# A change to a kernel

A Trainium2 kernel in raw Bass. Each change is traced through the code before it is run; then its result is given, and at the end why.

## The inputs

The reference program's inputs, by name, type and shape:

~~~text
x: float32 [16, 512, 256]
adj: float32 [512, 512]
L0_gnn_Wq: float32 [256, 256]
L0_gnn_Wk: float32 [256, 256]
L0_gnn_Wv: float32 [256, 256]
L1_gnn_weight: float32 [256, 256]
L1_gnn_bias: float32 [256]
L2_gnn_w3_w: float32 [256, 512]
L2_gnn_w3_b: float32 [256]
L2_gnn_u3_w: float32 [256, 256]
L2_gnn_u3_b: float32 [256]
L2_gnn_w4_w: float32 [256, 512]
L2_gnn_w4_b: float32 [256]
L2_gnn_w5_w: float32 [256, 512]
L2_gnn_w5_b: float32 [256]
L2_gnn_u5_w: float32 [256, 256]
L2_gnn_u5_b: float32 [256]
L3_gnn_Wq: float32 [256, 256]
L3_gnn_bq: float32 [256]
L3_gnn_Wk: float32 [256, 256]
L3_gnn_bk: float32 [256]
L3_gnn_Wv: float32 [256, 256]
L3_gnn_bv: float32 [256]
L3_gnn_Wo: float32 [256, 256]
L3_gnn_bo: float32 [256]
~~~

## The kernel

This version passes the check below. Parts that the changes do not touch are left out, as marked.

~~~python
import numpy as np
from contextlib import ExitStack
import concourse.bass as bass
from concourse import mybir
F32 = mybir.dt.float32
F32R = mybir.dt.float32r
ALU = mybir.AluOpType
ACT = mybir.ActivationFunctionType
AX = mybir.AxisListType
P = 128
STEPS = 3
HEADS = 8
EPS = 1e-5
NEG = 1.0e9
def gnn_stack(nc, x, x_t, adj, wq0, wk0, wv0, w1, b1, w3, bw3, u3, bu3, w4, bw4, w5, bw5, u5, bu5,
              wq, bq, wk, bk, wv, bv, wo, bo, out):
    B, N, D = x.shape
    NT = N // P
    DT = D // P
# ... lines 20 to 23 left out
    RING = 8
# ... lines 25 to 29 left out
    with ExitStack() as ctx:
# ... lines 31 to 38 left out
        W = {n: sb(f"W_{n}", [P, 2, DT, D], F32R) for n in wnames}
        ident = sb("ident", [P, P])
        ones1 = sb("ones1", [P, 1])
# ... lines 42 to 45 left out
        dinv = sb("dinv", [P, NT])
# ... lines 47 to 57 left out
        rnorm = sb("rnorm", [P, NT])
# ... lines 59 to 62 left out
        ra = sb("ra", [P, 8 * UNIT], F32R)
# ... lines 64 to 76 left out
        AB0 = rview(2, DT, N)
# ... lines 78 to 82 left out
        X3T = rview(7, DT, N)
        SC = fview(0, RING, N)
        X4 = fview(RING * N, NT, D)
        LATER = (RING + 2) * N
        REL = fview(LATER, NT, N)
# ... lines 88 to 91 left out
        XIN = fview(LATER + 2 * DT * N, NT, D)
        XT = fview(LATER + 3 * DT * N, DT, N)
# ... lines 94 to 100 stand in the diff
        def natural(b):
            return ps[:, b:b + 2, :].rearrange("p b (t d) -> p (b t) d", d=D)
        def half(c):
            return slice(2 * c, 2 * c + 2)
# ... lines 105 to 120 left out
        s_ps = sem("gram_ps"); rel_f = sem("rel_masked"); rel_h = sem("rel_h"); rel_l = sem("rel_l")
        sq_f = sem("rel_squared"); ssq_ps = sem("ssq_ps"); ssq_c = sem("ssq_copied"); rn_r = sem("rnorm_ready")
        sq_s = sem("squares_summed")
        u_ps = sem("u_ps"); u_h = sem("u_h"); u_l = sem("u_l"); o_ps = sem("o_ps")
# ... lines 125 to 128 left out
        t_ps = sem("t_ps"); t_h = sem("t_h"); t_l = sem("t_l"); o1_ps = sem("o1_ps")
# ... lines 130 to 136 left out
        x3_r = sem("x3_ready"); xc_r = sem("x3_plus_const")
        x3_ps = sem("x3T_ps"); x3_h = sem("x3T_h"); x3_l = sem("x3T_l")
        qk_ps = sem("qk_ps"); qk_h = sem("qk_h"); qk_l = sem("qk_l")
        vv_ps = sem("v_ps"); vv_r = sem("v_ready")
# ... lines 141 to 144 left out
        pv = sem("pv_done")
        ot_h = sem("ot_h"); ot_l = sem("ot_l"); yo_ps = sem("attn_out_ps")
        x4a = sem("x4_summed"); x4_r = sem("x4_ready")
        c_g = sem("dve_chain_g"); c_t = sem("dve_chain_t"); c_o = sem("dve_chain_o")
        gates = {"dve": sem("dve_gate"), "pool": sem("pool_gate"), "sp": sem("sp_gate")}
        def settle(eng, who):
            eng.sem_inc(gates[who], 1)
# ... lines 152 to 154 left out
        stq0, st1 = [xn[:, 0, 2 * k:2 * k + 2, :] for k in range(2)]
        sto = xn[:, 1, 0:2, :]
# ... lines 157 to 169 stand in the diff
                return ap.rearrange("(t p) d -> p t d", p=P)
            sp.dma_start(adj_n[:, :, :], rows(adj)).then_inc(adj_in, 16)
            for dst, src in ((stk0, wk0), (stq0, wq0), (stv0, wv0)):
                sp.dma_start(dst, rows(src)).then_inc(w0_in, 16)
            sp.dma_start(XT, xtv[0]).then_inc(xt_in, 16)
            for group, loads in ((w2_in, ((st4, w4), (st3, w3), (st5, w5), (stu3, u3), (stu5, u5))),
                                 (w3_in, ((stq, wq), (st1, w1), (stkk, wk), (stvv, wv), (sto, wo)))):
                for dst, src in loads:
                    sp.dma_start(dst, rows(src)).then_inc(group, 16)
                if group is w2_in:
                    sp.dma_start(XIN, xv[0]).then_inc(x_in, 16)
            with nc.allow_non_contiguous_dma("a few words of bias"):
                for k, src in ((BW3, bw3), (BU3, bu3), (BW4, bw4), (BW5, bw5), (BU5, bu5), (BQ, bq), (BK, bk), (BV, bv)):
                    sp.dma_start(cols[:, k, :], src.rearrange("(t p) -> p t", p=P)).then_inc(w3_in, 16)
            sp.dma_start(b1row[:, :], b1.rearrange("(a d) -> a d", a=1).broadcast_to((P, D))).then_inc(w3_in, 16)
            sp.dma_start(crow[:, :], bo.rearrange("(a d) -> a d", a=1).broadcast_to((P, D))).then_inc(w3_in, 16)
            def body(i, t, o):
                if i is not None:
                    sp.wait_ge(xT_l, i + 1)
                    settle(sp, "sp")
                    sp.dma_start(XT, xtv[(i + 1) % B]).then_inc(xt_in, 16)
                if t is not None:
                    for n in range(HEADS):
                        gr, slot = n // 4, n % 4
# ... lines 194 to 200 stand in the diff
                        r = slot * HD
                        for c, parts in enumerate((slice(0, 3, 2), slice(1, 4, 2), slice(0, 4, 3), slice(1, 3, 1))):
                            sp.dma_start(f32(STK[c * HD:(c + 1) * HD, slot, :, :]),
                                         f32(SRC[r:r + HD, 1 - gr, parts, :])).then_inc(stk[slot], 16)
                if o is not None:
                    sp.wait_ge(x4_r, o + 1)
                    settle(sp, "sp")
                    sp.dma_start(ov[o], X4).then_inc(out_done, 16)
                if i is not None:
# ... lines 210 to 216 stand in the diff
        @block.gpsimd
        def _(gp):
# ... lines 219 to 221 left out
            nc.gpsimd.memset(ones1[:, :], 1.0).then_inc(s_pool, 1)
            gp.wait_ge(s_pool, consts + 4)
            nc.gpsimd.affine_select(out=ident[:, :], in_=ident[:, :], compare_op=ALU.not_equal, fill=1.0,
                                    base=0, pattern=[[-1, P]], channel_multiplier=1).then_inc(s_pool, 1)
            gp.wait_ge(s_dve, deg + 1)
            nc.gpsimd.tensor_tensor(dtmp[:, 2, :], dtmp[:, 1, :], mhalf[:, 0:NT], ALU.pow).then_inc(s_pool, 1)
            def xT_lo(b):
                gp.wait_ge(xT_h, b + 1)
                nc.gpsimd.tensor_tensor(HTS[:, L], XT, f32(HTS[:, H]), ALU.subtract).then_inc(xT_l, 1)
            xT_lo(0)
            gp.wait_ge(w3_in, 16 * W3_LOADS)
            nc.gpsimd.tensor_scalar(stq, stq, float(HD) ** -0.5, 1.0, ALU.mult, ALU.mult).then_inc(s_pool, 1)
            for k, name in enumerate(DIRECT):
                gp.wait_ge(s_act, wd_h + k + 1)
                nc.gpsimd.tensor_tensor(W[name][:, L], direct[name], f32(W[name][:, H]),
                                        ALU.subtract).then_inc(s_pool, 1)
            gp.wait_ge(s_pool, wd_l + ND)
            gp.wait_ge(s_pe, crow_ps + 1)
            nc.gpsimd.tensor_scalar(mask[:, :, :], adj_n[:, :, :], -1.0, NEG, ALU.add, ALU.mult).then_inc(s_pool, 1)
            def split_x(i):
                gp.wait_ge(x_in, 16 * i + 16)
                if not (isinstance(i, int) and i == 0):
                    gp.wait_ge(a_ps, i * 6)
                settle(gp, "pool")
                nc.gpsimd.tensor_scalar(XNS[:, H], XIN, 1.0, 1.0, ALU.mult, ALU.mult).then_inc(xs_h, 1)
                gp.wait_ge(xs_h, i + 1)
                nc.gpsimd.tensor_tensor(XNS[:, L], XIN, f32(XNS[:, H]), ALU.subtract).then_inc(xs_l, 1)
            def rstd_of(k, b):
                for c in range(2):
                    gp.wait_ge(ln_v[k], b * 2 + (c + 1))
                    nc.gpsimd.tensor_tensor(rstd[:, k, half(c)], veps[:, k, half(c)], mhalf[:, 0:2],
                                            ALU.pow).then_inc(ln_r[k], 1)
            def probabilities(b, k):
                gp.wait_ge(ex, b * TILES + (2 * k + 2))
                nc.gpsimd.tensor_tensor(rsum[:, 2 * k:2 * k + 2], esum[:, 2 * k:2 * k + 2], mhalf[:, 4:6],
                                        ALU.pow).then_inc(rs_r, 1)
                gp.wait_ge(rs_r, b * CHUNKS + (k + 1))
                settle(gp, "pool")
                for u in range(2):
                    g = (2 * k + u) % RING
# ... lines 262 to 272 stand in the diff
                ins.then_inc(signal, 1)
            def body(i, t, o):
                if o is not None:
                    probabilities(o, 15)
                if t is not None:
                    rstd_of(2, t)
                if i is not None:
                    split_x(i)
                    squares(i)
                    gp.wait_ge(ssq_c, i + 1)
                    nc.gpsimd.tensor_tensor(rnorm[:, :], ssq[:, :], mhalf[:, 0:NT], ALU.pow).then_inc(rn_r, 1)
                    rstd_of(0, i)
                    gp.wait_ge(x1_r, i + 1)
                    add_row(xg, b1row, xb_r)
                if t is not None:
                    probabilities(t, 0)
                if i is not None:
                    rstd_of(1, i)
                if t is not None:
                    for k in range(1, 6):
                        probabilities(t, k)
                if o is not None:
                    rstd_of(3, o)
                if t is not None:
                    for k in range(6, 15):
                        if k >= 10 and k < 10 + NT:
                            if k == 10:
                                gp.wait_ge(x3_ps, t * 2 + 2)
                                if o is not None:
                                    gp.wait_ge(out_done, o * 16 + 16)
                                if isinstance(t, int) and t == 0:
                                    gp.wait_ge(s_dve, biases + 1)
                            ins = nc.gpsimd.tensor_tensor(X4[:, k - 10], x3[:, k - 10], crow[:, :], ALU.add)
                            if k == 9 + NT:
                                ins.then_inc(xc_r, 1)
                        probabilities(t, k)
                        if k == 13 and i is not None:
# ... lines 310 to 316 stand in the diff
            def xT_hi(b):
                act.wait_ge(xt_in, 16 * b + 16)
# ... lines 319 to 322 left out
            for k, name in enumerate(VIA_PSUM):
# ... lines 324 to 326 left out
                copy(W[name][:, H], ps[:, WT_BANK[k], :].rearrange("p (a b) -> p a b", a=DT)).then_inc(s_act, 1)
            act.wait_ge(s_dve, adjT_l + NT)
            nc.scalar.activation(REL, f32(adjT[:, L]), ACT.Abs, accum_out=inexact[:, 0:1]).then_inc(s_act, 1)
            act.wait_ge(w3_in, 16 * W3_LOADS)
            for name in DIRECT:
                if name == "wq":
                    act.wait_ge(s_pool, wq_s + 1)
                copy(W[name][:, H], direct[name]).then_inc(s_act, 1)
            def body(i, t, o):
# ... lines 336 to 342 left out
                def exponentials(b, k):
                    for s in (2 * k, 2 * k + 1):
                        act.wait_ge(ttr, b * TILES + (s + 1))
                        nc.scalar.activation(SC[:, s % RING], SC[:, s % RING], ACT.Exp, bias=nmax[:, s:s + 1],
                                             scale=-1.0, accum_out=esum[:, s:s + 1]).then_inc(ex, 1)
# ... lines 348 to 350 left out
                def tiles_hi(dst, b, ready, signal):
                    for d in range(DT):
                        act.wait_ge(ready, i * 2 + (d + 1))
                        copy(dst[:, H, d], ps[:, b + d]).then_inc(signal, 1)
                def y_hi(d):
                    act.wait_ge(y_ps, i * 2 + (d + 1))
                    copy(AB0[:, H, d], ps[:, 2 + d]).then_inc(y_h, 1)
                def rel_hi(c):
                    act.wait_ge(rel_f, i * 2 + (c + 1))
                    copy(RELH[:, half(c)], REL[:, half(c)]).then_inc(rel_h, 1)
                def qk_hi(k):
                    act.wait_ge(qk_ps, t * 4 + (k + 1))
                    if isinstance(t, int) and t == 0:
                        act.wait_ge(s_dve, biases + 1)
                    nc.scalar.activation(SRC[:, 1 - k // 2, 2 * (k % 2)], ps[:, QK_BANK[k]], ACT.Identity,
                                         bias=cols[:, (BQ, BK)[k % 2], k // 2:k // 2 + 1]).then_inc(qk_h, 1)
# ... lines 367 to 372 left out
                    prob_copy(o, 14, 0)
                if i is not None:
# ... lines 375 to 381 stand in the diff
                if o is not None:
                    prob_copy(o, 15, 1)
                if t is not None:
                    for d in range(DT):
                        act.wait_ge(x3_ps, t * 2 + (d + 1))
                        copy(X3T[:, H, d], ps[:, 4 + d]).then_inc(x3_h, 1)
                if i is not None:
                    rel_hi(1)
# ... lines 390 to 414 stand in the diff
                        copy(XNS[:, H, half(c)], xg[:, half(c)]).then_inc(xn_h, 1)
                    for d in range(DT):
                        act.wait_ge(hT_ps, i * 2 + (d + 1))
                        copy(hT[:, d], ps[:, 2 + d]).then_inc(h_c, 1)
# ... lines 419 to 427 stand in the diff
                        for d in range(DT):
# ... lines 429 to 438 stand in the diff
                        for d in range(DT):
                            act.wait_ge(r_ps, m + (d + 1))
                            nc.scalar.activation(tr[:, d], ps[:, 2 + d], ACT.Tanh, bias=cols[:, BR, d:d + 1],
# ... lines 442 to 448 stand in the diff
                    if i is not None:
                        for d in range(DT):
                            act.wait_ge(z_ps, m + (d + 1))
                            nc.scalar.activation(tz[:, d], ps[:, 2 + d], ACT.Tanh, bias=cols[:, BZ, d:d + 1],
                                                 scale=0.5).then_inc(z_t, 1)
                        if j == STEPS - 1:
# ... lines 455 to 463 stand in the diff
                            act.wait_ge(v_ps, m + (d + 1))
                            nc.scalar.activation(thv[:, d], ps[:, d], ACT.Tanh,
                                                 bias=cols[:, BH, d:d + 1]).then_inc(v_t, 1)
                    if t is not None:
                        prob_copy(t, A, 0)
                    if i is not None and j < STEPS - 1:
# ... lines 470 to 475 stand in the diff
                        prob_copy(t, B_, 0)
                    if i is not None and j < STEPS - 1:
                        for c in range(2):
                            act.wait_ge(tp_ps, m + (c + 1))
# ... lines 480 to 486 stand in the diff
            steps = [0]
            def prep(ins):
# ... lines 489 to 496 left out
            for s in range(NT):
                dve.wait_ge(s_act, adjT_h + s + 1)
                TT(adjT[:, L, s], ps[:, s, :], f32(adjT[:, H, s]), ALU.subtract).then_inc(s_dve, 1)
# ... lines 500 to 504 left out
            TT(st3[:, :, 0:D], st3[:, :, 0:D], st4[:, :, 0:D], ALU.subtract).then_inc(s_dve, 1)
            TT(st5[:, :, 0:D], st5[:, :, 0:D], st5[:, :, D:2 * D], ALU.add).then_inc(s_dve, 1)
            TS(stu5, stu5, 0.5, None, ALU.mult).then_inc(s_dve, 1)
# ... lines 508 to 534 left out
            def body(i, t, o):
# ... lines 536 to 538 left out
                def mark(which, ins):
                    count[which] += 1
                    ins.then_inc(chains[which][0], 1)
                    return count[which]
                def after(which, n):
                    s, b, per = chains[which]
                    dve.wait_ge(s, b * per + n)
                def stats_of(which, x, k, c):
                    for s in (2 * c, 2 * c + 1):
                        ins = nc.vector.bn_stats(stats[:, k, s, :], x[:, s, :])
                    return mark(which, ins)
                def aggregate(which, k, c, n):
                    after(which, n)
                    settle(dve, "dve")
                    for s in (2 * c, 2 * c + 1):
                        ins = nc.vector.bn_aggr(mv[:, k, s, :], stats[:, k, s, :])
                    return mark(which, ins)
                def variance(which, k, c, n):
                    after(which, n)
                    TS(veps[:, k, half(c)], mv[:, k, half(c), 1], EPS, None, ALU.add).then_inc(ln_v[k], 1)
                def normalize(dst, x, k, c, b, signal=None):
                    dve.wait_ge(ln_r[k], b * 2 + (c + 1))
                    for s in (2 * c, 2 * c + 1):
# ... lines 562 to 575 stand in the diff
                def out_lo(b, gr):
                    dve.wait_ge(ot_h, b * 2 + (gr + 1))
                    TT(OT[:, L, gr], ps[:, O_BANK, :], f32(OT[:, H, gr]), ALU.subtract).then_inc(ot_l, 1)
                def masked(k):
                    if k == 0 and isinstance(t, int) and t == 0:
                        dve.wait_ge(s_pool, mask_r + 1)
                    for u in range(2):
                        s = 2 * k + u
                        dve.wait_ge(sc_ps, t * TILES + (s + 1))
                        settle(dve, "dve")
                        nc.vector.tensor_tensor_reduce(
                            out=SC[:, s % RING], in0=ps[:, 4 + u], in1=mask[:, 2 * (k % 8 // 4) + u], scale=-1.0,
                            scalar=3.0e38, op0=ALU.add, op1=ALU.min, accum_out=nmax[:, s:s + 1]).then_inc(ttr, 1)
                def rel_of(c):
                    dve.wait_ge(s_ps, i * 2 + (c + 1))
                    TT(REL[:, half(c)], pair(2 * c), adj_n[:, half(c)], ALU.mult).then_inc(rel_f, 1)
                def rel_lo(c):
                    dve.wait_ge(rel_h, i * 2 + (c + 1))
                    TT(RELL[:, half(c)], REL[:, half(c)], f32(RELH[:, half(c)]), ALU.subtract).then_inc(rel_l, 1)
                def qk_lo(k):
                    dve.wait_ge(qk_h, t * 4 + (k + 1))
                    STT(SRC[:, 1 - k // 2, 2 * (k % 2) + L], ps[:, QK_BANK[k]],
                        cols[:, (BQ, BK)[k % 2], k // 2:k // 2 + 1], f32(SRC[:, 1 - k // 2, 2 * (k % 2)]),
                        ALU.add, ALU.subtract).then_inc(qk_l, 1)
# ... lines 600 to 616 left out
                if t is not None:
                    if o is not None:
                        dve.wait_ge(xc_r, o + 1)
# ... lines 620 to 631 left out
                if i is not None:
                    tile_lo(UB, 0, 0, u_h, i * 2 + 1, u_l)
                    tile_lo(UB, 0, 1, u_h, i * 2 + 2, u_l)
# ... lines 635 to 637 left out
                if i is not None:
                    dve.wait_ge(ssq_ps, i + 1)
                    nc.vector.tensor_copy(ssq[:, :], ps[:, 0, 0:NT]).then_inc(ssq_c, 1)
# ... lines 641 to 657 stand in the diff
                        n = mark("g", TT(rsd[:, half(c)], rstd[:, 0, half(c)], dinv[:, half(c)], ALU.mult))
                        after("g", n)
                        for s in (2 * c, 2 * c + 1):
                            ins = TS(XS[:, s], xg[:, s], mv[:, 0, s, 0:1], rsd[:, s:s + 1], ALU.subtract, ALU.mult)
                        ins.then_inc(x1s_f, 1)
                    for c in range(2):
                        dve.wait_ge(x1s_h, i * 2 + (c + 1))
# ... lines 665 to 689 stand in the diff
                    for c in range(2):
# ... lines 691 to 701 stand in the diff
                for j in range(STEPS):
                    A, B_, C, E = [4 * (j + 1) + k for k in range(4)]
                    if o is not None and j == 1:
                        normalize(X4, X4, 3, 0, o)
                        normalize(X4, X4, 3, 1, o, x4_r)
                    if i is not None:
                        m = i * 6 + 2 * j
                        for d in range(DT):
                            tile_lo(AB0, 0, d, a_h, m + (d + 1), a_l)
# ... lines 711 to 718 stand in the diff
                    if i is not None:
                        for d in range(DT):
                            dve.wait_ge(r_t, m + (d + 1))
                            after("g", mark("g", STT(tr[:, d], tr[:, d], 1.0, hT[:, d], ALU.add, ALU.mult)))
# ... lines 723 to 736 stand in the diff
                            after("g", mark("g", TT(thv[:, d], thv[:, d], hT[:, d], ALU.subtract)))
                            dve.wait_ge(z_t, m + (d + 1))
                            after("g", mark("g", STT(tz[:, d], tz[:, d], 1.0, thv[:, d], ALU.add, ALU.mult)))
                            STT(hT[:, d], tz[:, d], 0.5, hT[:, d], ALU.mult, ALU.add).then_inc(h_f, 1)
                        if j < STEPS - 1:
                            for d in range(DT):
                                dve.wait_ge(hT_h, m + (2 + d + 1))
                                TT(HTS[:, L, d], hT[:, d], f32(HTS[:, H, d]), ALU.subtract).then_inc(hT_l, 1)
                            for c in range(2):
# ... lines 746 to 754 stand in the diff
            def mm3(dst, w_h, w_l, m_h, m_l, first, last, again=False):
                mm(dst, w_h, m_h, start=first, stop=False, skip_group_check=again)
                mm(dst, w_l, m_h, start=False, stop=False, skip_group_check=again)
                return mm(dst, w_h, m_l, start=False, stop=last, skip_group_check=again)
# ... lines 759 to 762 left out
            def natural_tiles(b, src, w, c, signal):
                for s in (2 * c, 2 * c + 1):
                    cols_s = slice(s * P, (s + 1) * P)
                    for d in range(DT):
                        ins = mm3(natural(b)[:, s], src[:, H, d, cols_s], src[:, L, d, cols_s], w[:, H, d], w[:, L, d],
                                  d == 0, d == DT - 1)
                if signal is not None:
                    ins.then_inc(signal, 1)
                return ins
# ... lines 772 to 817 left out
            mm(ps[0:1, 4, 0:1], inexact[:, 1:2], ones1[:, :], start=True, stop=True).then_inc(s_pe, 1)
# ... lines 819 to 824 left out
            def body(i, t, o):
                first = isinstance(i, int) and i == 0
                def score(k):
                    slot = k % 4
                    if k % 8 < 4:
# ... lines 830 to 837 stand in the diff
                        q = 2 * (k % 8 // 4) + u
                        mm(ps[:, 4 + u, :], STK[:, slot, 0, q * P:(q + 1) * P], STK[:, slot, 1, :],
                           start=True, stop=True).then_inc(sc_ps, 1)
                def back(b, k, c):
                    if c == 0:
                        pe.wait_ge(nrm, b * TILES + (2 * k + 2))
                    if k == 0 and c == 0:
                        pe.wait_ge(vv_r, b + 1)
                    else:
                        pe.wait_ge(pt_c, b * TILES + (2 * k + c))
                    dst = ps[:, PT_BANK, :].rearrange("p (a b) -> p a b", a=2)
                    for a in range(2):
                        for u in range(2):
                            kt = 2 * c + a
                            ins = nc.tensor.transpose(dst[:, a, u * P:(u + 1) * P],
                                                      SC[:, (2 * k + u) % RING, kt * P:(kt + 1) * P], ident[:, :])
                    ins.then_inc(pt_ps, 1)
                def values(b, m):
                    gr, hf = m // 2, m % 2
                    pe.wait_ge(pt_c, b * TILES + 8 * (m + 1))
                    if m == 2:
                        pe.wait_ge(ot_l, b * 2 + 1)
# ... lines 860 to 911 left out
                if i is not None:
                    pe.wait_ge(xs_l, i + 1)
                    for s in range(NT):
                        if s % 2 == 0:
                            pe.wait_ge(rel_l, i * 2 + (s // 2 + 1))
                        for q in range(DT):
# ... lines 918 to 920 left out
                            if s == NT - 1:
# ... lines 922 to 929 stand in the diff
                    ins.then_inc(qk_ps, 1)
                if t is not None:
                    pe.wait_ge(x3_l, t * 2 + 2)
                    if isinstance(t, int) and t == 0:
                        pe.wait_ge(s_pool, wd_l + ND)
# ... lines 935 to 956 stand in the diff
                if t is not None:
                    score(0)
                if i is not None:
                    if first:
                        pe.wait_ge(s_pool, wd_l + ND)
                    for d in range(DT):
                        pe.wait_ge(t_l, i * 2 + (d + 1))
                        for s in range(NT):
                            c = slice(s * P, (s + 1) * P)
                            ins = mm3(natural(2)[:, s], AB0[:, H, d, c], AB0[:, L, d, c],
                                      W["w1"][:, H, d], W["w1"][:, L, d], d == 0 and s % 2 == 0, d == DT - 1, True)
                            if d == DT - 1 and s % 2 == 1:
# ... lines 969 to 980 stand in the diff
                            pe.wait_ge(x2_r, i * 2 + (s // 2 + 1))
                        for d in range(DT):
                            ins = nc.tensor.transpose(ps[:, 2 + d, s * P:(s + 1) * P], xg[:, s, d * P:(d + 1) * P],
# ... lines 984 to 986 left out
                def u3_of(j):
                    if j > 0:
                        pe.wait_ge(z_t, i * 6 + 2 * j)
                    for d in range(DT):
                        pe.wait_ge(hT_l, i * 6 + (2 * j + d + 1))
                        for q in range(DT):
                            block_of(2, W["u3"], HTS, q, d, d == 0, False)
                for j in range(STEPS):
                    Z, D_, A, B_, C, E = [4 * j + k for k in range(2, 8)]
                    if i is not None:
# ... lines 997 to 1023 stand in the diff
                            for q in range(DT):
# ... lines 1025 to 1041 stand in the diff
                            for q in range(DT):
                                ins = block_of(0, W["u5"], AB1, q, d, False, d == DT - 1)
                                if d == DT - 1:
# ... lines 1045 to 1055 stand in the diff
                        if i is not None:
                            pe.wait_ge(h_f, m + (d + 1))
                            for s in range(NT):
                                ins = nc.tensor.transpose(natural(0)[:, s, d * P:(d + 1) * P],
                                                          hT[:, d, s * P:(s + 1) * P], ident[:, :])
                                if d == DT - 1 and s % 2 == 1:
# ... lines 1062 to 1068 stand in the diff
        "L3_gnn_Wq", "L3_gnn_bq", "L3_gnn_Wk", "L3_gnn_bk", "L3_gnn_Wv", "L3_gnn_bv", "L3_gnn_Wo", "L3_gnn_bo"]
def kernel(**inputs):
# ... lines 1071 to 1075 left out
    for name in _INS:
        a = np.ascontiguousarray(laid.get(name, inputs.get(name)))
        arrays[f"in_{name}"] = a
        args.append(nc.dram_tensor(f"in_{name}", a.shape, mybir.dt.from_np(a.dtype), kind="ExternalInput").ap())
    shape = tuple(inputs["x"].shape)
    args.append(nc.dram_tensor("out_0", shape, F32, kind="ExternalOutput").ap())
# ... lines 1082 to 1084 left out
~~~

## The check

Each version is built for the chip and then run in the instruction-level simulator with its race detector on. The run must end, and the outputs must be finite and agree with the reference within bounds. A version can fail by a data race, a semaphore race, a deadlock, NaN or inf, wrong values, a read of memory that it has not written, or a refusal by the build. The simulator fills memory that was never written with NaN and refuses most reads of bytes that still belong to an earlier tile.

## Change 1, to the kernel above

~~~diff
--- before.py
+++ after.py
@@ -94,7 +94,7 @@
         xg, x3 = xn[:, 0], xn[:, 1]
         ps = ctx.enter_context(nc.psum_tensor("ps", [P, 8, N], F32))
         PT_BANK, O_BANK = 6, 7
-        QK_BANK = (6, 7, 6, 7)
+        QK_BANK = (6, 7, 0, 1)
         CHAIN_G, CHAIN_T, CHAIN_O = 2 * 6 + 2 + 8 * STEPS, 4, 4
         def pair(b):
             return ps[:, b:b + 2, :]
@@ -157,13 +157,9 @@
         stq, stkk, stvv = [mask[:, k, :].rearrange("p (a b) -> p a b", a=DT) for k in range(3)]
         direct = {"w1": st1, "wk": stkk, "wv": stvv, "wo": sto, "wq": stq}
         bvb = mask[:, 3, 0:DT * P].rearrange("p (a b) -> p a b", a=DT)
-        def passes(eng, body):
-            body(0, None, None)
-            body(1, 0, None)
-            with eng.Fori(0, B - 2) as it:
-                body(it + 2, it + 1, it)
-            body(None, B - 1, B - 2)
-            body(None, None, B - 1)
+        def passes(body):
+            for k in range(B + 2):
+                body(*[b if 0 <= b < B else None for b in (k, k - 1, k - 2)])
         @block.sync
         def _(sp):
             def rows(ap):
@@ -194,7 +190,7 @@
                         if slot == 0:
                             sp.wait_ge(qk_l, t * 4 + (2 * gr + 2))
                         if n == 2:
-                            sp.wait_ge(vv_ps, t + 1)
+                            sp.wait_ge(qk_ps, t * 4 + 4)
                         if gr == 1:
                             sp.wait_ge(sc_ps, t * TILES + (2 * (4 + slot) + 2))
                         settle(sp, "sp")
@@ -210,7 +206,7 @@
                     sp.wait_ge(h_f, i * 6 + 6)
                     settle(sp, "sp")
                     sp.dma_start(XIN, xv[(i + 1) % B]).then_inc(x_in, 16)
-            passes(sp, body)
+            passes(body)
             sp.wait_ge(x_in, 16 * (B + 1))
             sp.wait_ge(xt_in, 16 * (B + 1))
             sp.wait_ge(out_done, 16 * B)
@@ -262,11 +258,9 @@
                     nc.gpsimd.tensor_scalar(SC[:, g], SC[:, g], rsum[:, 2 * k + u:2 * k + u + 1], 1.0,
                                             ALU.mult, ALU.mult).then_inc(nrm, 1)
             def squares(i):
-                gp.wait_ge(sq_f, i + 1)
-                for s in range(1, NT):
-                    nc.gpsimd.tensor_tensor(REL[:, 0], REL[:, 0], REL[:, s], ALU.add).then_inc(sq_s, 1)
-                    if s < NT - 1:
-                        gp.wait_ge(sq_s, i * (NT - 1) + s)
+                for c in range(2):
+                    gp.wait_ge(sq_f, i * 2 + (c + 1))
+                    nc.gpsimd.tensor_tensor(REL[:, 2 * c], REL[:, 2 * c], REL[:, 2 * c + 1], ALU.add).then_inc(sq_s, 1)
             def add_row(x, row, signal):
                 for s in range(NT):
                     ins = nc.gpsimd.tensor_tensor(x[:, s], x[:, s], row[:, :], ALU.add)
@@ -310,7 +304,7 @@
                             xT_lo(i + 1)
                 elif i is not None:
                     xT_lo(i + 1)
-            passes(gp, body)
+            passes(body)
         @block.scalar
         def _(act):
             copy = nc.scalar.copy
@@ -375,7 +369,6 @@
                     y_hi(1)
                 if o is not None:
                     prob_copy(o, 14, 1)
-                    exponentials(o, 15)
                     prob_copy(o, 15, 0)
                 if i is not None:
                     rel_hi(0)
@@ -390,25 +383,28 @@
                 if o is not None:
                     out_hi(o, 1)
                 if i is not None:
-                    act.wait_ge(rel_l, i * 2 + 2)
-                    nc.scalar.activation(REL[:, :, :], REL[:, :, :], ACT.Square).then_inc(sq_f, 1)
+                    for c in range(2):
+                        act.wait_ge(rel_l, i * 2 + (c + 1))
+                        nc.scalar.activation(REL[:, half(c)], REL[:, half(c)], ACT.Square).then_inc(sq_f, 1)
                     tiles_hi(UB, 0, u_ps, u_h)
                 if t is not None:
-                    for k in range(4):
-                        qk_hi(k)
+                    qk_hi(0)
+                    qk_hi(1)
                 if i is not None:
                     for c in range(2):
                         act.wait_ge(x1s_f, i * 2 + (c + 1))
                         copy(XNS[:, H, half(c)], XS[:, half(c)]).then_inc(x1s_h, 1)
-                if i is not None:
-                    tiles_hi(AB0, 0, t_ps, t_h)
-                if t is not None:
-                    exponentials(t, 0)
+                if t is not None:
                     act.wait_ge(vv_ps, t + 1)
                     copy(vf[:, :, :], natural(6)).then_inc(vv_r, 1)
+                if i is not None:
+                    tiles_hi(AB0, 0, t_ps, t_h)
+                if t is not None:
+                    exponentials(t, 0)
+                    qk_hi(2)
+                    qk_hi(3)
                     prob_copy(t, 0, 0)
                     prob_copy(t, 0, 1)
-                    exponentials(t, 1)
                 if i is not None:
                     for c in range(2):
                         act.wait_ge(x2_r, i * 2 + (c + 1))
@@ -419,9 +415,13 @@
                     for d in range(DT):
                         act.wait_ge(h_c, i * 2 + (d + 1))
                         copy(HTS[:, H, d], hT[:, d]).then_inc(hT_h, 1)
+                if t is not None:
+                    exponentials(t, 1)
                 for j in range(STEPS):
                     Z, D_, A, B_, C, E = [4 * j + k for k in range(2, 8)]
                     m = None if i is None else i * 6 + 2 * j
+                    if t is not None and j == 1:
+                        exponentials(t, Z)
                     if t is not None and j > 0:
                         exponentials(t, D_)
                     if i is not None:
@@ -429,10 +429,9 @@
                             act.wait_ge(a_ps, m + (d + 1))
                             copy(AB0[:, H, d], ps[:, d]).then_inc(a_h, 1)
                     if t is not None and j == 0:
+                        exponentials(t, 2)
                         prob_copy(t, 1, 0)
-                        exponentials(t, 2)
                         prob_copy(t, 1, 1)
-                        exponentials(t, 3)
                     if t is not None and j == 2:
                         out_hi(t, 0)
                     if i is not None:
@@ -442,7 +441,7 @@
                                                  scale=0.5).then_inc(r_t, 1)
                     if t is not None:
                         prob_copy(t, Z, 0)
-                        exponentials(t, A)
+                        exponentials(t, D_ if j == 0 else A)
                         if j > 0:
                             exponentials(t, B_)
                         prob_copy(t, Z, 1)
@@ -455,9 +454,9 @@
                             xT_hi(i + 1)
                     if t is not None:
                         if j == 0:
-                            exponentials(t, B_)
+                            exponentials(t, A)
                         prob_copy(t, D_, 0)
-                        exponentials(t, C)
+                        exponentials(t, B_ if j == 0 else C)
                         prob_copy(t, D_, 1)
                     if i is not None:
                         for d in range(DT):
@@ -470,6 +469,8 @@
                         h_hi(0)
                     if t is not None:
                         prob_copy(t, A, 1)
+                        if j == STEPS - 1:
+                            exponentials(t, E)
                     if i is not None and j < STEPS - 1:
                         h_hi(1)
                     if t is not None:
@@ -480,7 +481,7 @@
                             copy(XNS[:, H, half(c)], natural(0)[:, half(c)]).then_inc(xn_h, 1)
                     if t is not None:
                         prob_copy(t, B_, 1)
-            passes(act, body)
+            passes(body)
         @block.vector
         def _(dve):
             TT, STT, TS = nc.vector.tensor_tensor, nc.vector.scalar_tensor_tensor, nc.vector.tensor_scalar
@@ -562,14 +563,13 @@
                         ins = TS(dst[:, s], x[:, s], mv[:, k, s, 0:1], rstd[:, k, s:s + 1], ALU.subtract, ALU.mult)
                     if signal is not None:
                         ins.then_inc(signal, 1)
-                def statistics(which, x, k, sums):
-                    marks = []
+                def sums_and_statistics(k, ready, scale, x):
                     for c in range(2):
-                        after(which, sums[c])
-                        marks.append(stats_of(which, x, k, c))
-                    marks = [aggregate(which, k, c, marks[c]) for c in range(2)]
-                    for c in range(2):
-                        variance(which, k, c, marks[c])
+                        dve.wait_ge(ready, i * 2 + (c + 1))
+                        for s in (2 * c, 2 * c + 1):
+                            ins = STT(xg[:, s], natural(2)[:, s], scale[:, s:s + 1], x[:, s], ALU.mult, ALU.add)
+                        after("g", mark("g", ins))
+                        variance("g", k, c, aggregate("g", k, c, stats_of("g", xg, k, c)))
                 def tile_lo(dst, b, d, ready, value, signal):
                     dve.wait_ge(ready, value)
                     TT(dst[:, L, d], ps[:, b + d], f32(dst[:, H, d]), ALU.subtract).then_inc(signal, 1)
@@ -641,17 +641,7 @@
                     dve.wait_ge(rn_r, i + 1)
                     if first:
                         dve.wait_ge(s_pool, wd_l + ND)
-                    sums = []
-                    for c in range(2):
-                        dve.wait_ge(o_ps, i * 2 + (c + 1))
-                        for s in (2 * c, 2 * c + 1):
-                            ins = STT(xg[:, s], natural(2)[:, s], rnorm[:, s:s + 1], XIN[:, s], ALU.mult, ALU.add)
-                        sums.append(mark("g", ins))
-                    statistics("g", xg, 0, sums)
-                if o is not None:
-                    dve.wait_ge(yo_ps, o * 2 + 2)
-                    dve.wait_ge(xc_r, o + 1)
-                    TT(X4, natural(4), X4, ALU.add).then_inc(x4a, 1)
+                    sums_and_statistics(0, o_ps, rnorm, XIN)
                 if i is not None:
                     for c in range(2):
                         dve.wait_ge(ln_r[0], i * 2 + (c + 1))
@@ -665,25 +655,21 @@
                         TT(XNS[:, L, half(c)], XS[:, half(c)], f32(XNS[:, H, half(c)]), ALU.subtract).then_inc(x1s_l, 1)
                     normalize(xg, xg, 0, 0, i)
                     normalize(xg, xg, 0, 1, i, x1_r)
+                if o is not None:
+                    dve.wait_ge(yo_ps, o * 2 + 2)
+                    dve.wait_ge(xc_r, o + 1)
+                    TT(X4, natural(4), X4, ALU.add).then_inc(x4a, 1)
+                if i is not None:
                     tile_lo(AB0, 0, 0, t_h, i * 2 + 1, t_l)
+                    tile_lo(AB0, 0, 1, t_h, i * 2 + 2, t_l)
+                if t is not None:
+                    masked(0)
+                if i is not None:
+                    dve.wait_ge(xb_r, i + 1)
+                    sums_and_statistics(1, o1_ps, dinv, xg)
                 if t is not None:
                     qk_lo(2)
-                if i is not None:
-                    tile_lo(AB0, 0, 1, t_h, i * 2 + 2, t_l)
-                if t is not None:
                     qk_lo(3)
-                    masked(0)
-                if i is not None:
-                    dve.wait_ge(xb_r, i + 1)
-                    sums = []
-                    for c in range(2):
-                        dve.wait_ge(o1_ps, i * 2 + (c + 1))
-                        for s in (2 * c, 2 * c + 1):
-                            ins = STT(xg[:, s], natural(2)[:, s], dinv[:, s:s + 1], xg[:, s], ALU.mult, ALU.add)
-                        sums.append(mark("g", ins))
-                    statistics("g", xg, 1, sums)
-                if t is not None:
-                    masked(1)
                 if i is not None:
                     normalize(xg, xg, 1, 0, i, x2_r)
                     normalize(xg, xg, 1, 1, i, x2_r)
@@ -691,11 +677,13 @@
                         dve.wait_ge(xn_h, i * 6 + (c + 1))
                         TT(XNS[:, L, half(c)], xg[:, half(c)], f32(XNS[:, H, half(c)]), ALU.subtract).then_inc(xn_l, 1)
                 if t is not None:
-                    masked(2)
+                    masked(1)
                 if i is not None:
                     for d in range(DT):
                         dve.wait_ge(hT_h, i * 6 + (d + 1))
                         TT(HTS[:, L, d], hT[:, d], f32(HTS[:, H, d]), ALU.subtract).then_inc(hT_l, 1)
+                if t is not None:
+                    masked(2)
                 if o is not None:
                     dve.wait_ge(x4a, o + 1)
                     x4_0, x4_1 = stats_of("o", X4, 3, 0), stats_of("o", X4, 3, 1)
@@ -711,8 +699,8 @@
                     if t is not None:
                         if j == 0:
                             masked(3)
-                        masked(A)
-                        if j > 0:
+                        else:
+                            masked(A)
                             masked(B_)
                         if j == 2:
                             out_lo(t, 0)
@@ -723,14 +711,17 @@
                             after("g", mark("g", nc.vector.tensor_copy(AB1[:, H, d], tr[:, d])))
                             TT(AB1[:, L, d], tr[:, d], f32(AB1[:, H, d]), ALU.subtract).then_inc(rh_l, 1)
                     if t is not None and j == 0:
-                        masked(B_)
+                        masked(A)
                     if o is not None and j == 0:
                         x4_0, x4_1 = aggregate("o", 3, 0, x4_0), aggregate("o", 3, 1, x4_1)
                         variance("o", 3, 0, x4_0)
                         variance("o", 3, 1, x4_1)
                     if t is not None:
+                        if j == 0:
+                            masked(B_)
                         masked(C)
-                        masked(E)
+                        if j > 0:
+                            masked(E)
                     if i is not None:
                         for d in range(DT):
                             dve.wait_ge(v_t, m + (d + 1))
@@ -746,9 +737,11 @@
                                 dve.wait_ge(xn_h, m + (2 + c + 1))
                                 TT(XNS[:, L, half(c)], natural(0)[:, half(c)], f32(XNS[:, H, half(c)]),
                                    ALU.subtract).then_inc(xn_l, 1)
+                    if t is not None and j == 0:
+                        masked(E)
                 for which, (s, b, per) in chains.items():
                     assert b is None or count[which] == per, (which, count[which])
-            passes(dve, body)
+            passes(body)
         @block.tensor
         def _(pe):
             mm = nc.tensor.matmul
@@ -830,8 +823,6 @@
                         pe.wait_ge(stk[slot], t * 128 + 64 * (k // 8 + 1))
                     if k == 0 and o is not None:
                         pe.wait_ge(x4a, o + 1)
-                    if k == 0 and o is None:
-                        pe.wait_ge(x3_l, t * 2 + 2)
                     for u in range(2):
                         if k > 0:
                             pe.wait_ge(ttr, t * TILES + (2 * k - 1 + u))
@@ -922,8 +913,6 @@
                                 ins.then_inc(u_ps, 1)
                 def qk_of(k):
                     w, c = W[("wq", "wk")[k % 2]], slice(k // 2 * P, (k // 2 + 1) * P)
-                    if k >= 2:
-                        pe.wait_ge(qk_l, t * 4 + (k - 1))
                     for d in range(DT):
                         ins = mm3(ps[:, QK_BANK[k], :], w[:, H, d, c], w[:, L, d, c], X3T[:, H, d], X3T[:, L, d],
                                   d == 0, d == DT - 1)
@@ -935,22 +924,27 @@
                     if o is not None:
                         pe.wait_ge(ot_l, o * 2 + 2)
                     qk_of(0)
+                if i is not None:
+                    pe.wait_ge(u_l, i * 2 + 1)
+                    pe.wait_ge(sq_s, i * 2 + 2)
+                    for s in range(NT):
+                        for c in (0, 2):
+                            ins = mm(ps[:, 0, s:s + 1], REL[:, c, s * P:(s + 1) * P], ones1[:, :],
+                                     start=c == 0, stop=c == 2)
+                    ins.then_inc(ssq_ps, 1)
+                if t is not None:
                     qk_of(1)
                 if i is not None:
                     pe.wait_ge(u_l, i * 2 + 2)
                     natural_tiles(2, UB, W["wv0"], 0, o_ps)
-                    pe.wait_ge(sq_s, i * (NT - 1) + (NT - 1))
-                    for s in range(NT):
-                        ins = mm(ps[:, 0, s:s + 1], REL[:, 0, s * P:(s + 1) * P], ones1[:, :], start=True, stop=True)
-                    ins.then_inc(ssq_ps, 1)
                     natural_tiles(2, UB, W["wv0"], 1, o_ps)
                 if o is not None:
-                    pe.wait_ge(ot_l, o * 2 + 2)
                     natural_tiles(4, OT, W["wo"], 0, yo_ps)
                     natural_tiles(4, OT, W["wo"], 1, yo_ps)
                 if t is not None:
-                    qk_of(2)
-                    qk_of(3)
+                    pe.wait_ge(qk_l, t * 4 + 2)
+                    natural_tiles(6, X3T, W["wv"], 0, None)
+                    natural_tiles(6, X3T, W["wv"], 1, vv_ps)
                 if i is not None:
                     pe.wait_ge(ssq_c, i + 1)
                     gather(XNS, x1s_l, i * 2 + 1, t_ps)
@@ -969,12 +963,10 @@
                                 ins.then_inc(o1_ps, 1)
                 if t is not None:
                     score(1)
-                    pe.wait_ge(qk_l, t * 4 + 4)
-                    natural_tiles(6, X3T, W["wv"], 0, None)
-                    natural_tiles(6, X3T, W["wv"], 1, vv_ps)
+                    qk_of(2)
+                    qk_of(3)
                     back(t, 0, 0)
                     back(t, 0, 1)
-                    score(2)
                 if i is not None:
                     for s in range(NT):
                         if s % 2 == 0:
@@ -997,27 +989,29 @@
                         m = i * 6 + 2 * j
                         if j > 0:
                             u3_of(j)
+                        elif t is not None:
+                            pe.wait_ge(qk_l, t * 4 + 4)
                         gather(XNS, xn_l, m + 1, a_ps)
                     if t is not None:
-                        if j == 0:
-                            back(t, 1, 0)
-                            score(3)
-                        else:
-                            score(A)
+                        score(2 if j == 0 else A)
                     if i is not None and j == 0:
                         u3_of(j)
                     if t is not None and j == 0:
-                        back(t, 1, 1)
-                    if i is not None:
-                        for d in range(DT):
+                        back(t, 1, 0)
+                    for d in range(DT):
+                        if i is not None:
                             pe.wait_ge(a_l, m + (d + 1))
                             for q in range(DT):
                                 ins = block_of(2, W["w4"], AB0, q, d, False, d == DT - 1)
                                 if d == DT - 1:
                                     ins.then_inc(r_ps, 1)
+                        if t is not None and j == 0 and d == 0:
+                            back(t, 1, 1)
+                            score(3)
                     if t is not None:
                         back(t, Z, 0)
-                        score(A if j == 0 else B_)
+                        if j > 0:
+                            score(B_)
                     if i is not None:
                         pe.wait_ge(a_l, m + 2)
                         for d in range(DT):
@@ -1025,17 +1019,18 @@
                                 block_of(0, W["w5"], AB0, q, d, d == 0, False)
                     if t is not None:
                         back(t, Z, 1)
-                        score(B_ if j == 0 else C)
-                    if i is not None:
-                        for q in range(DT):
+                        score(A if j == 0 else C)
+                    for q in range(DT):
+                        if i is not None:
                             pe.wait_ge(r_t, m + (q + 1))
                             for d in range(DT):
                                 ins = block_of(2, W["wd"], AB0, q, d, False, d == DT - 1, True)
                             ins.then_inc(z_ps, 1)
-                    if t is not None:
+                        if t is not None and j == 0 and q == 0:
+                            back(t, D_, 0)
+                            score(B_)
+                    if t is not None and j > 0:
                         back(t, D_, 0)
-                        if j == 0:
-                            score(C)
                     for d in range(DT):
                         if i is not None:
                             pe.wait_ge(rh_l, m + (d + 1))
@@ -1045,11 +1040,13 @@
                                     ins.then_inc(v_ps, 1)
                         if t is not None and d == 0:
                             back(t, D_, 1)
-                            score(E)
+                            score(C if j == 0 else E)
                     if t is not None:
                         back(t, A, 0)
                         values(t, j)
                         back(t, A, 1)
+                        if j == 0:
+                            score(E)
                     if i is not None:
                         pe.wait_ge(v_t, m + 2)
                     for d in range(DT):
@@ -1062,7 +1059,7 @@
                                     ins.then_inc(tp_ps, 1)
                         if t is not None:
                             back(t, B_, d)
-            passes(pe, body)
+            passes(body)
 _INS = ["x", "x_T", "adj", "L0_gnn_Wq", "L0_gnn_Wk", "L0_gnn_Wv", "L1_gnn_weight", "L1_gnn_bias",
         "L2_gnn_w3_w", "L2_gnn_w3_b", "L2_gnn_u3_w", "L2_gnn_u3_b", "L2_gnn_w4_w", "L2_gnn_w4_b",
         "L2_gnn_w5_w", "L2_gnn_w5_b", "L2_gnn_u5_w", "L2_gnn_u5_b",
~~~

### Trace

1. Hunks in order.
 - `QK_BANK` becomes (6, 7, 0, 1): Q/K products 2 and 3 move to PSUM banks 0 and 1.
 - `passes` is unrolled: B+2 calls, None for an index outside 0..B-1.
 - SP: at n == 2 the wait `vv_ps` becomes `qk_ps` at t*4+4.
 - Pool: `squares` waits on `sq_f` per half, adds pairs into REL columns 0 and 2, two `sq_s` per sample.
 - ACT: squares by halves; `qk_hi(2)`, `qk_hi(3)` after `exponentials(t, 0)`; V copy before `t_ps`; later exponentials shifted, chunk 15 moved into j = 2.
 - DVE: `sums_and_statistics` replaces `statistics`; the X4 sum follows `x1_r`; `qk_lo(2)`, `qk_lo(3)` and the `masked` calls shift.
 - PE: `score(0)` loses its `x3_l` wait and `qk_of` its `qk_l` wait; ssq goes before `qk_of(1)` with two accumulating matmuls per column; the `ot_l` wait before the output projection goes; V moves before the t gather; scores and backs shift.

2. Unrolling: k = 0 gives (0, None, None), k = 1 gives (1, 0, None), then (k, k-1, k-2), then (None, B-1, B-2) and (None, None, B-1). This is the old sequence, so the branches that need i or t still vanish in the last call. Each removed wait must be judged there too.

3. Are banks 0 and 1 free for `qk_of(2)` and `qk_of(3)`? Their previous content is the t gather, read by ACT (`t_h`) and DVE (`t_l`). The w1 matmuls, earlier on PE, execute `pe.wait_ge(t_l, i * 2 + (d + 1))` for d = 0 and 1. The next writer is `gather(XNS, xn_l, m + 1, a_ps)`, behind the new `pe.wait_ge(qk_l, t * 4 + 4)`. With i None neither gather is issued, and `x3_l` is awaited at the start of the t branch. The banks close.

4. Bank 0 for ssq: `pe.wait_ge(u_l, i * 2 + 1)` follows the ACT and DVE reads of u tile 0, which is bank 0; u tile 1 is bank 1. The ssq pair is c = 0 with start, then c = 2 with stop, for each single column. The Trainium skill's PSUM page says that a first matmul clears written bits over the whole bank in its quadrants. Is a partial sum lost? Each column finishes its pair before the next column starts, and cleared bits leave data in place. Column s is therefore safe. `ssq_c` then guards the t gather.

5. `sq_s`: two increments per sample, threshold i*2+2. The additions write REL[:, 0] and REL[:, 2], from disjoint halves, after `sq_f` i*2+1 and i*2+2. ACT squares half c after `rel_l` i*2+c+1, so DVE has finished reading that half. The counts agree.

6. Banks 6 and 7: the t branch waits for `ot_l` o*2+2 before `qk_of(0)` when o exists. V rewrites both after `pe.wait_ge(qk_l, t * 4 + 2)`, meaning `qk_lo(0)` and `qk_lo(1)` are done. `back(t, 0, 0)` waits for `vv_r`. X3T's last readers are now `qk_of(2)` and `qk_of(3)`, and SP waits for `qk_ps` t*4+4 before slot 2. V precedes them on PE, and matmuls complete in program order. This closes on the printed lines.

7. Does the ring SC (8 slots, four chunks) hold? `score(k)` must follow `back(k-4, 1)` on PE.
 - j = 0: back(0), scores 2 and 3, back(2), score 4, back(3,0), score 5 (back 1 done), back(3,1), score 6 (back 2 done), back(4), score 7 (back 3 done).
 - j = 1: score 8 after back 4, 9 after back 5, 10 after back 6, 11 after back 7.
 - j = 2 repeats this with +4, ending in score 15 after back 11.
 All hold, because `masked(k)` waits for `sc_ps`.

8. Deadlock? First t trip.
 - `score(0)` needs `stk[0]` (`qk_l` 2), and x4a where o exists. DVE computes X4 after `x1_r`, which needs none of `score(0)`.
 - `score(1)` needs `ttr` 1 and 2 from `masked(0)`. DVE then does `sums_and_statistics(1)` from `o1_ps`, issued before `score(1)`.
 - `qk_hi(2)` follows `exponentials(t, 0)`, which needs only `masked(0)`. `qk_lo(2)` follows.
 - `score(2)` needs `qk_ps` 4 through SP and `masked(1)`, both earlier.
 - `back(1, 1)` needs `pt_c` 3 from `prob_copy(1, 0)`, behind `exponentials(2)`, behind `masked(2)`; `score(2)` is already issued.
 - `score(5)` needs `masked(4)`, which follows `r_t` on DVE; `r_ps` precedes it on PE. `score(6)` needs `masked(5)`; `score(7)` needs `masked(6)`.
 - `masked(7)` follows `xn_l`, whose transposes come after `score(7)`; `score(8)` needs it only in j = 1.
 ACT's exponentials cover 0 to 15 once each: 11 is `D_` and 15 is `E` at j = 2. No cycle appears.

9. DVE chain count: `sums_and_statistics` makes, per half, one mark each for sum, stats and aggregate, so 6 per call and 12 for two calls. `CHAIN_G` keeps its 2*6 term.

10. The removed `ot_l` wait. Before, the block read `pe.wait_ge(ot_l, o * 2 + 2)` and then `natural_tiles(4, OT, W["wo"], 0, yo_ps)`. Who now orders the reads of OT? In passes with t, PE executes the same wait ahead of `qk_of(0)`, so OT is complete. That wait sits inside `if t is not None:`.

11. Last call, k = B+1: i = None, t = None, o = B-1. The t branch with its `ot_l` wait is skipped, and so is the new `qk_l` wait. PE goes from finishing sample B-1's P·V to `natural_tiles(4, OT, W["wo"], 0, yo_ps)`, which contains no wait and reads `src[:, H, d, ...]` and `src[:, L, d, ...]` for d = 0 and 1.

12. Can an earlier wait cover this? `values(b, 2)` waits for `ot_l` b*2+1, covering group 0 only. Group 1 is written after the last P·V: ACT's `out_hi(o, 1)` writes OT H and DVE's `out_lo(o, 1)` executes `TT(OT[:, L, gr], ps[:, O_BANK, :], ...).then_inc(ot_l, 1)`. Both consume what the last `values` call leaves in bank 7, so they run after PE's P·V while PE moves on. The Trainium skill's architecture page says that engines are independent processors synchronised only through semaphores. PE's order supplies no edge from ACT or DVE. PE lines 860 to 911 are left out and could hold another wait; nothing printed shows one, and the removed line was the only printed guard when t is None.

13. Consequence: for d = 1, PE reads OT group 1 while ACT and DVE have yet to write it. It holds sample B-2's numbers, so wrong output could follow, but the unordered accesses come first under the race detector. X4's sum waits only for `yo_ps`, which repairs nothing.

14. Weighing: banks, ring, counts and the wait graph close. The one open access is the final projection's read of OT group 1, unordered on every schedule in the last pass. The forecast is a data race between PE's OT reads and the ACT and DVE writes; wrong values would only be its consequence.

Verdict before the run: it fails with a data race (chance of passing: 6 in 100).

### Result

The version failed with a data race.

~~~text
RaceCondition: Single-core race (core 0)
WRITE(ra) without proper synchronization with prior op READ(ra) which is PE instruction #11165, but this WRITE is only synchronized with PE instructions through #11159.
Prior Instruction I-28243 :  PE Matmult out=[dt.float32@ps_set+2048:[[4096, 128], [1, 256]]] in=[dt.float32r@W_wo_set+768:[[1024, 128], [1, 256]], dt.float32r@ra_set+8704:[[16384, 128], [1, 128]]] start_tensor_calc=False stop_tensor_calc=True tile_size=(128, 128) tile_position=(0, 0) 
Current Instruction I-7643 : ACT TensorCopy wait:S[pv_done]>=64 out=[dt.float32r@ra_set+8704:[[16384, 128], [1, 512]]] in=[dt.float32@ps_set+3584:[[4096, 128], [1, 512]]]  update:S[ot_h]++1
~~~

## Trying a fix

Steps 10 to 12 found this fault. PE instruction #11165, the sixth matmul after #11159, reads OT H group 1 at `ra_set+8704`; ACT I-7643, `pv_done>=64`, overwrites it. The repair restores the deleted `ot_l` wait, the only place active when t is None.

~~~diff
--- before.py
+++ after.py
@@ -940,4 +940,5 @@
                     natural_tiles(2, UB, W["wv0"], 1, o_ps)
                 if o is not None:
+                    pe.wait_ge(ot_l, o * 2 + 2)
                     natural_tiles(4, OT, W["wo"], 0, yo_ps)
                     natural_tiles(4, OT, W["wo"], 1, yo_ps)
~~~

`out_lo(o, 1)` raises `ot_l` only after `ot_h`, so the threshold o*2+2 puts both writes of OT group 1 before the projection reads it. Neither writer needs the projection, so the wait adds no cycle; in passes with t it repeats one already met. No count changes. The remaining risk is a second fault hidden by this one, in the moved ring or bank accesses or on left-out lines; the last pass was nearly reached before the stop. Chance of passing: 88 in 100.

The patched version passed the check.

The run confirms that the restored wait removes the race in the simulator; the patched version was not run on a chip. It cures the fault and gives up only that deletion. No run shown tested any of the other hunks by itself. "the only place active when t is None" is false: hoisting the twin wait above `qk_of(0)` out of `if t is not None:` also works. "nearly reached" is false: only the last call lacked the wait, so it was reached.

## Why change 1 failed

The Trainium skill's architecture page gives the rule: engines synchronise only through semaphores, and unsynced access to the same memory is a real hazard, so the same read would be unordered on a chip. `pv_done` orders ACT after P·V, not PE after ACT. Before the change `pe.wait_ge(ot_l, o * 2 + 2)` protected the projection in every call with o, the last included.

The trace in hindsight. Step 11 decided it: `if t is not None:` takes the other `ot_l` wait away in the last call. In step 13, "X4's sum waits only for `yo_ps`" is false: the code also has `dve.wait_ge(xc_r, o + 1)`. That wait does not order OT, so the finding stands. Step 13's "It holds sample B-2's numbers" is a guess, since the definition of OT in `ra` is left out, and a wrong one: SRC shares these words, and `qk_lo(2)` and `qk_lo(3)` of sample B-1 have rewritten them. Step 12 left open a wait in left-out lines; the message settles that none orders this read. Only the ACT write is named; the DVE write of the low half was not reported, and follows from the code. The patched version, which adds back one line, supports the closings of steps 3 to 9 in the simulator only.

To carry over. When a wait is deleted as a duplicate of an earlier one on the same engine, check that the earlier one waits for at least the same count and runs before the guarded access in every call that makes that access. Here the last call makes it, while the sample behind the `if` of the earlier wait is None.
